# Bilinear field-pair interactions over embeddings, followed by a three-layer MLP

A Trainium2 kernel in raw Bass, and a series of changes to it. Each change is traced through the code, then its result is given.

The kernel handles 2048 samples in four chunks of 512 and takes 40 fields in ten groups of four. Most embeddings of the fields in `HOT_FIELDS` come from one-hot columns in `hot` multiplied by three bf16 parts of the table; the others are gathered into `rows` and transposed by the DVE, and both kinds end in `eT`. For each of 53 quads per chunk the PE's `transform` writes transformed embeddings to two of three bank pairs of `tps`, the DVE multiplies them with `eT` into one of three slots of `prods`, and the PE's `reduce` sums them into `zps`. ScalarE drains `zps` to `zs`, and the MLP of the previous chunk and the look-ups of the next are placed between quads by `SIDES`. Semaphores such as `t_filled`, `multiplied`, `reduced`, `z_drained` and `hot_used` order the engines.

## The inputs

The reference program's inputs, by name, type and shape:

~~~text
dense_ctx: float32 [2048, 16]
ids: int32 [2048, 40]
tbl_0: float32 [1000, 32]
tbl_1: float32 [1250, 32]
tbl_2: float32 [1000, 32]
tbl_3: float32 [12500, 32]
tbl_4: float32 [1000, 32]
tbl_5: float32 [125000, 32]
tbl_6: float32 [12500, 32]
tbl_7: float32 [1000, 32]
tbl_8: float32 [1000, 32]
tbl_9: float32 [12500, 32]
tbl_10: float32 [12500, 32]
tbl_11: float32 [1000, 32]
tbl_12: float32 [125000, 32]
tbl_13: float32 [1000, 32]
tbl_14: float32 [125000, 32]
tbl_15: float32 [1250, 32]
tbl_16: float32 [125000, 32]
tbl_17: float32 [1250, 32]
tbl_18: float32 [1000, 32]
tbl_19: float32 [1250, 32]
tbl_20: float32 [1000, 32]
tbl_21: float32 [125000, 32]
tbl_22: float32 [125000, 32]
tbl_23: float32 [1000, 32]
tbl_24: float32 [12500, 32]
tbl_25: float32 [125000, 32]
tbl_26: float32 [1000, 32]
tbl_27: float32 [12500, 32]
tbl_28: float32 [1250, 32]
tbl_29: float32 [12500, 32]
tbl_30: float32 [1250, 32]
tbl_31: float32 [1000, 32]
tbl_32: float32 [1000, 32]
tbl_33: float32 [1000, 32]
tbl_34: float32 [1000, 32]
tbl_35: float32 [1250, 32]
tbl_36: float32 [1000, 32]
tbl_37: float32 [1250, 32]
tbl_38: float32 [1000, 32]
tbl_39: float32 [1250, 32]
W_top1: float32 [796, 512]
b_top1: float32 [512]
W_top2: float32 [512, 256]
b_top2: float32 [256]
W_top3: float32 [256, 1]
L0_rec_W: float32 [780, 32, 32]
~~~

## The kernel

This version passes the check below.

~~~python
from contextlib import ExitStack
import numpy as np
import concourse.bass as bass
from concourse import mybir
F32 = mybir.dt.float32
BF16 = mybir.dt.bfloat16
I32 = mybir.dt.int32
I16 = mybir.dt.int16
ACT = mybir.ActivationFunctionType
ALU = mybir.AluOpType
PART = 128
BATCH, FIELDS, EMB, DENSE = 2048, 40, 32, 16
HID1, HID2 = 512, 256
CHUNK = 512
CHUNKS = BATCH // CHUNK
Q = PART // EMB
GROUPS = FIELDS // Q
GATHERS = CHUNK // EMB
PAIRS = FIELDS * (FIELDS - 1) // 2
PER_KT = EMB // Q
DENSE_ROW = Q * (PER_KT - 1)
M1, M2 = HID1 // PART, HID2 // PART
def plan_quads():
    def inside(g, rs):
        others = [q for q in range(Q) if q not in rs]
        return [(r, (g, g, tuple(sorted(rs[at + 1:] + others)))) for at, r in enumerate(rs)]
    def packed(a, b, c, d):
        a, b, c, d = inside(a, [0, 1, 2]), inside(b, [3, 0, 1]), inside(c, [2, 3, 0]), inside(d, [1, 2, 3])
        return [dict(a + b[:1]), dict(b[1:] + c[:2]), dict(c[2:] + d)]
    quads = []
    for g in range(1, GROUPS):
        quads += [{r: (g, c, tuple(range(Q))) for r in range(Q)} for c in range(g)]
        if g == 1:
            a, b = inside(0, [0, 1, 2]), inside(1, [2, 3, 0])
            quads += [dict(a[:2] + b[:2]), dict(a[2:] + b[2:])]
        elif (g - 1) % Q == 0:
            quads += packed(*range(g - Q + 1, g + 1))
    return quads
QUAD = plan_quads()
QUADS = len(QUAD)
TOTAL = CHUNKS * QUADS
KT = -(-QUADS // PER_KT)
assert QUADS % PER_KT < PER_KT and sum(len(qs) for quad in QUAD for _, _, qs in quad.values()) == PAIRS
def groups_of(n):
    return {g for entry in QUAD[n].values() for g in entry[:2]}
def first_quad(g):
    return next(n for n in range(QUADS) if g in groups_of(n))
def last_quad(g):
    return [n for n in range(QUADS) if g in groups_of(n)][-1]
def halves_of(n):
    halves = []
    for half in range(2):
        there = [(r, QUAD[n][r][1]) for r in (2 * half, 2 * half + 1) if r in QUAD[n]]
        if len(there) == 2 and there[0][1] == there[1][1]:
            halves.append([(there[0][1], there[0][0], there[1][0])])
        else:
            halves.append([(c, r, r) for r, c in there])
    assert all(halves)
    return halves
ROW_SLOTS, ET_SLOTS, PROD_SLOTS = 6, 13, 3
PAIR_BANKS = 3
TRANSPOSE_AHEAD = 2
LOADS = [(0, 3), (3, 10), (10, 21), (21, 36), (36, QUADS)]
SPLITS = [(0, 0), (0, 1), (1, 0), (1, 1), (2, 0), (2, 1)]
ROUNDS = [(0, 0), (0, 1), (1, 0), (1, 1), (2, 0), (2, 1)]
LAYERS = [(KT, M1), (M1, M2), (M2, 1)]
MLP_OUTS = M1 + M2 + 1
MLP_STEPS = [(layer_, m_, k_) for layer_, (ins_, outs_) in enumerate(LAYERS)
             for m_ in range(outs_) for k_ in range(ins_)]
def mlp_out(layer, m):
    return sum(outs for _, outs in LAYERS[:layer]) + m
HOT_ROWS = 1000
HOT_FIELDS = [0, 2, 4, 7, 8, 11, 13, 18, 20, 23, 26, 31]
PERM = HOT_FIELDS + [f for f in range(FIELDS) if f not in HOT_FIELDS]
HOT_GROUPS = len(HOT_FIELDS) // Q
HOT_COUNT = (3, 3, 2, 2)
HOTS = [(t, g) for t in range(CHUNKS) for g in range(HOT_COUNT[t])]
GATHERED = [(t, g) for t in range(CHUNKS) for g in range(HOT_COUNT[t], GROUPS)]
UNITS, PARTS_OF = 8, 3
HOT_SLOTS = 4
def batches(steps):
    tiles = {}
    for step in steps:
        tiles.setdefault(step[1:4], []).append(step)
    cut = []
    for tile in tiles.values():
        starts = list(range(0, len(tile) - 1, 2))
        cut += [tile[a:b] for a, b in zip(starts, starts[1:] + [len(tile)])]
    return cut
def plan_sides():
    sides = {at: [] for at in range(0, TOTAL, 2)}
    for u in range(UNITS):
        if u >= HOT_SLOTS:
            sides[0].append(("hot", 2, u))
    for t in range(CHUNKS):
        mlp = [("mlp", t - 1) + step for step in MLP_STEPS] if t > 0 else []
        ahead = [[[("hot", h, u)] for u in range(UNITS)] for h, (t_, _) in enumerate(HOTS) if t_ == t + 1]
        first = LAYERS[0][0] * LAYERS[0][1]
        work = batches(mlp[:first]) + sum(ahead[:1], []) + batches(mlp[first:]) + sum(ahead[1:], [])
        costs = [sum(SIDE_COST[item[0]] for item in block) for block in work]
        a, b = (t * QUADS + n for n in SIDE_QUADS[t > 0])
        cycles = [at for at in sides if a <= at < b]
        done = 0
        for cycle, at in enumerate(cycles):
            share = sum(costs) * (cycle + 1) / len(cycles)
            while done < len(work) and sum(costs[:done]) + costs[done] / 2 <= share:
                if sides[at] and work[done][0][0] == "mlp":
                    break
                sides[at] += work[done]
                done += 1
        assert done == len(work)
    return sides
SIDE_COST = {"mlp": 0.9, "hot": 0.82}
SIDE_QUADS = [(8, QUADS - 1), (3, QUADS - 1)]
SIDES = plan_sides()
def use_of(item):
    return ("hot", item[1]) if item[0] == "hot" else ("mlp", item[1], mlp_out(item[2], item[3]))
USES = list(dict.fromkeys([("hot", 0), ("hot", 1)] + [use_of(item) for at in SIDES for item in SIDES[at]]))
USE_BEFORE = dict(zip(USES[1:], USES))
FIRST_UNIT = {item[1]: at for at, items in SIDES.items() for item in items if item[0] == "hot" and item[2] == 0}
SHORTENED_AT = {at - 4: h for h, at in FIRST_UNIT.items() if h > 2}
assert len(SHORTENED_AT) == len(HOTS) - 3 and min(SHORTENED_AT) >= 0
def wait(engine, semaphore, count):
    if count > 0:
        engine.wait_ge(semaphore, count)
def hots_until(t, g):
    return sum(h <= (t, g) for h in HOTS)
def gathered_until(t, g):
    return sum(h <= (t, g) for h in GATHERED)
def first_of_sum(kt, r):
    return next(n for n in range(kt * PER_KT, QUADS) if r in QUAD[n])
def last_of_sum(kt, r):
    return [n for n in range(kt * PER_KT, min((kt + 1) * PER_KT, QUADS)) if r in QUAD[n]][-1]
def build(nc, ids, bases, table, hot_ids, hot_table, dense, wt, w1, b1, w2, b2, w3, out):
    ctx = ExitStack()
    with ctx:
        def sb(name, shape, dt=F32):
            return ctx.enter_context(nc.sbuf_tensor(name, shape, dt))
        def sem(name):
            return ctx.enter_context(nc.semaphore(name))
        weights = sb("weights", [PART, QUADS, PART])
        rows = sb("rows", [PART, ROW_SLOTS, CHUNK])
        eT = sb("eT", [PART, ET_SLOTS, CHUNK])
        prods = sb("prods", [PART, PROD_SLOTS, Q, CHUNK])
        zs = sb("zs", [PART, 2, KT, CHUNK])
        h1s = sb("h1s", [PART, M1, CHUNK])
        h2s = sb("h2s", [PART, M2, CHUNK])
        y_row = sb("y_row", [1, CHUNK])
        w1s = sb("w1s", [PART, KT, HID1])
        w2s = sb("w2s", [PART, M1, HID2])
        w3s = sb("w3s", [PART, M2])
        b1s = sb("b1s", [PART, M1])
        b2s = sb("b2s", [PART, M2])
        idx = sb("idx", [PART, GROUPS, CHUNKS, GATHERS], I32)
        base = sb("base", [PART, GROUPS], I32)
        dense_s = sb("dense_s", [DENSE, CHUNK])
        ids32 = sb("ids32", [PART, Q, CHUNK], I32)
        ids16 = sb("ids16", [PART, 2, Q, CHUNK], I16)
        code = sb("code", [PART, UNITS], I32)
        hot = sb("hot", [PART, HOT_SLOTS, Q, CHUNK], BF16)
        parts = sb("parts", [PART, HOT_GROUPS, PARTS_OF, Q * UNITS * EMB], BF16)
        select = sb("select", [PART, EMB + DENSE_ROW])
        place = sb("place", [DENSE, Q, EMB])
        tps = ctx.enter_context(nc.psum_tensor("tps", [PART, PAIR_BANKS, 2, CHUNK], F32))
        zps = ctx.enter_context(nc.psum_tensor("zps", [PART, CHUNK], F32))
        mlp_ps = ctx.enter_context(nc.psum_tensor("mlp_ps", [PART, CHUNK], F32))
        spare = zs[:, :, :, :].rearrange("p a k c -> p (a k c)")
        group_cols = Q * UNITS * EMB
        raw_parts = [spare[:, g * group_cols:(g + 1) * group_cols] for g in range(HOT_GROUPS)]
        spare_ids = spare[:, HOT_GROUPS * group_cols:HOT_GROUPS * group_cols + Q * CHUNK].bitcast(I32)
        wide_ids = [spare_ids if h == 1 else ids32[:, :, :].rearrange("p q c -> p (q c)") for h in range(len(HOTS))]
        between_banks = [mlp_ps[:, :]] * MLP_OUTS
        last_banks = [mlp_ps[:, :]] + [tps[:, at // 2, at % 2, :] for at in range(MLP_OUTS - 1)]
        ids_loaded = sem("ids_loaded")
        ids_based = sem("ids_based")
        rows_gathered = [sem(f"rows_gathered{s}") for s in range(ROW_SLOTS)]
        w_loaded = [sem(f"w_loaded{s}") for s in range(len(LOADS))]
        hot_ids_loaded = [sem(f"hot_ids_loaded{s}") for s in range(2)]
        hot_table_loaded = [sem(f"hot_table_loaded{g}") for g in range(HOT_GROUPS)]
        ids_short = sem("ids_short")
        rounded = sem("rounded")
        remainder = sem("remainder")
        hot_made = sem("hot_made")
        hot_used = sem("hot_used")
        hot_drained = sem("hot_drained")
        code_built = sem("code_built")
        consts_built = sem("consts_built")
        place_built = sem("place_built")
        mlp_loaded = sem("mlp_loaded")
        dense_loaded = sem("dense_loaded")
        transposed = sem("transposed")
        t_filled = sem("t_filled")
        multiplied = sem("multiplied")
        reduced = sem("reduced")
        z_drained = sem("z_drained")
        mlp_filled = sem("mlp_filled")
        mlp_drained = sem("mlp_drained")
        y_stored = sem("y_stored")
        gather_order = list(dict.fromkeys(g for _, g in GATHERED))
        def based_at(g):
            return gather_order.index(g) + 1
        def slot_free(engine, k):
            if k >= ET_SLOTS:
                t, g = divmod(k - ET_SLOTS, GROUPS)
                engine.wait_ge(multiplied, 2 * (t * QUADS + last_quad(g) + 1))
        def groups_there(engine, t, n):
            for g in sorted(groups_of(n)):
                if first_quad(g) == n and g < HOT_COUNT[t]:
                    engine.wait_ge(hot_drained, hots_until(t, g))
                elif first_quad(g) == n:
                    engine.wait_ge(transposed, gathered_until(t, g))
        block = ctx.enter_context(nc.Block())
        @block.sync
        def _(sp):
            def load_ids(h):
                t, g = HOTS[h]
                src = hot_ids[g, t].partition_broadcast(PART)
                sp.dma_start(wide_ids[h], src).then_inc(hot_ids_loaded[h % 2], 16)
            def load_dense(t):
                wait(sp, reduced, (t - 1) * QUADS + PER_KT * (KT - 1) + 1)
                sp.dma_start(dense_s[:, :], dense[:, t * CHUNK:(t + 1) * CHUNK]).then_inc(dense_loaded, 16)
            def load_weights(a, b):
                for (from_, to), loaded in list(zip(LOADS, w_loaded))[a:b]:
                    sp.dma_start(weights[:, from_:to, :], wt[:, from_:to, :]).then_inc(loaded, 16)
            def load_table(g):
                sp.dma_start(raw_parts[g], hot_table[:, g]).then_inc(hot_table_loaded[g], 16)
            sp.dma_start(idx[:], ids).then_inc(ids_loaded, 16)
            sp.dma_start(base[:], bases).then_inc(ids_loaded, 16)
            load_table(0)
            load_ids(0)
            load_table(1)
            load_ids(1)
            load_weights(0, 1)
            load_table(2)
            load_weights(1, 2)
            for t in range(CHUNKS):
                for h in range(2, len(HOTS)):
                    if max(0, HOTS[h][0] - 1) == t:
                        if h == 2:
                            sp.wait_ge(hot_made, UNITS)
                        else:
                            sp.wait_ge(ids_short, h)
                        load_ids(h)
                    if h == 2 and t == 0:
                        load_weights(2, len(LOADS))
                load_dense(t)
        @block.gpsimd
        def _(pool):
            pool.iota(code[:, :], pattern=[[1, UNITS]], base=0, channel_multiplier=UNITS).then_inc(code_built, 1)
            pool.memset(place[:, :, :], 0.0).then_inc(place_built, 1)
            pool.wait_ge(place_built, 1)
            pool.affine_select(out=place[:, :, DENSE_ROW:], in_=place[:, :, DENSE_ROW:], compare_op=ALU.not_equal,
                               fill=1.0, base=0, pattern=[[-Q, Q], [-1, Q]],
                               channel_multiplier=1).then_inc(place_built, 1)
            for k, (t, g) in enumerate(GATHERED):
                wait(pool, ids_based, based_at(g))
                wait(pool, transposed, k - ROW_SLOTS + 1)
                for m in range(GATHERS):
                    pool.indirect_dma_start(
                        rows[:, k % ROW_SLOTS, m * EMB:(m + 1) * EMB], None, table,
                        bass.IndirectOffsetOnAxis(ap=idx[:, g, t, m:m + 1], axis=0),
                    ).then_inc(rows_gathered[k % ROW_SLOTS], 16)
        @block.scalar
        def _(act):
            def split_at(g, part):
                return SPLITS.index((g, part)) + 1
            def drain_z(t, kt):
                act.wait_ge(reduced, t * QUADS + min((kt + 1) * PER_KT, QUADS))
                act.activation(zs[:, t % 2, kt, :], zps[:, :], ACT.Copy).then_inc(z_drained, 1)
            def drain_mlp(t, banks, layer, m):
                out_tile = mlp_out(layer, m)
                act.wait_ge(mlp_filled, t * MLP_OUTS + out_tile + 1)
                if layer < 2:
                    dst, bias = [(h1s, b1s), (h2s, b2s)][layer]
                    act.activation(dst[:, m, :], banks[out_tile], ACT.Relu,
                                   bias=bias[:, m:m + 1]).then_inc(mlp_drained, 1)
                else:
                    wait(act, y_stored, t * 16)
                    act.activation(y_row[:, :], banks[out_tile][0:1, :], ACT.Copy).then_inc(mlp_drained, 1)
                    act.wait_ge(mlp_drained, t * MLP_OUTS + MLP_OUTS)
                    act.dma_start(out[0:1, t * CHUNK:(t + 1) * CHUNK], y_row[:, :]).then_inc(y_stored, 16)
            def shorten(h):
                act.wait_ge(hot_ids_loaded[h % 2], 16 * (h // 2 + 1))
                wait(act, hot_made, (h - 1) * UNITS)
                act.activation(ids16[:, h % 2].rearrange("p q c -> p (q c)"), wide_ids[h],
                               ACT.Copy).then_inc(ids_short, 1)
            def round_part(g, part):
                if part == 0:
                    act.wait_ge(hot_table_loaded[g], 16)
                else:
                    act.wait_ge(remainder, split_at(g, part - 1))
                act.activation(parts[:, g, part, :], raw_parts[g], ACT.Copy).then_inc(rounded, 1)
            def drain_hot(h):
                t, g = HOTS[h]
                act.wait_ge(hot_used, (h + 1) * UNITS)
                slot_free(act, t * GROUPS + g)
                act.activation(eT[:, (t * GROUPS + g) % ET_SLOTS, :], mlp_ps[:, :], ACT.Copy).then_inc(hot_drained, 1)
            round_part(0, 0)
            round_part(0, 1)
            shorten(0)
            round_part(1, 0)
            shorten(1)
            round_part(1, 1)
            for dst, src in ((w1s, w1), (w2s, w2), (w3s, w3), (b1s, b1), (b2s, b2)):
                act.dma_start(dst[:], src).then_inc(mlp_loaded, 16)
            drain_hot(0)
            round_part(2, 0)
            shorten(2)
            drain_hot(1)
            round_part(2, 1)
            act.wait_ge(remainder, HOT_GROUPS * (PARTS_OF - 1))
            for at in range(0, TOTAL, 2):
                if at in SHORTENED_AT:
                    shorten(SHORTENED_AT[at])
                if at == QUADS // 2 * 2:
                    act.wait_ge(mlp_loaded, 16 * 5)
                for kind, *step in SIDES[at]:
                    if kind == "mlp":
                        t, layer, m, k = step
                        if k == LAYERS[layer][0] - 1:
                            drain_mlp(t, between_banks, layer, m)
                for summed in (at - 1, at):
                    if summed >= 0 and (summed % QUADS == QUADS - 1 or summed % QUADS % PER_KT == PER_KT - 1):
                        drain_z(summed // QUADS, summed % QUADS // PER_KT)
                for kind, *step in SIDES[at]:
                    if kind == "hot":
                        h, u = step
                        if u == UNITS - 1:
                            drain_hot(h)
            drain_z(CHUNKS - 1, KT - 1)
            for layer, (_, outs) in enumerate(LAYERS):
                for m in range(outs):
                    drain_mlp(CHUNKS - 1, last_banks, layer, m)
            act.wait_ge(y_stored, 16 * CHUNKS)
        @block.vector
        def _(dve):
            def rest(g, part):
                dve.wait_ge(rounded, ROUNDS.index((g, part)) + 1)
                if part == 1:
                    dve.wait_ge(remainder, SPLITS.index((g, 0)) + 1)
                dst = raw_parts[g] if part == 0 else parts[:, g, 2, :]
                dve.tensor_tensor(dst, raw_parts[g], parts[:, g, part, :], ALU.subtract).then_inc(remainder, 1)
            def make_unit(h, u):
                short = h > 0 or u >= 2
                if h == 0 and u == 0:
                    dve.wait_ge(hot_ids_loaded[0], 16)
                    dve.wait_ge(code_built, 1)
                elif u == (2 if h == 0 else 0):
                    dve.wait_ge(ids_short, h + 1)
                wait(dve, hot_used, h * UNITS + u - HOT_SLOTS + 1)
                dve.tensor_scalar(hot[:, (h * UNITS + u) % HOT_SLOTS], ids16[:, h % 2] if short else ids32[:, :, :],
                                  code[:, u:u + 1], None, ALU.is_equal).then_inc(hot_made, 1)
            def make_units_of(at):
                for kind, *step in SIDES[at]:
                    if kind == "hot":
                        make_unit(*step)
            def transpose(k):
                t, g = GATHERED[k]
                dve.wait_ge(rows_gathered[k % ROW_SLOTS], (k // ROW_SLOTS + 1) * (16 * GATHERS))
                slot_free(dve, t * GROUPS + g)
                dve.transpose(eT[:, (t * GROUPS + g) % ET_SLOTS, :], rows[:, k % ROW_SLOTS, :]).then_inc(transposed, 1)
            dve.wait_ge(ids_loaded, 32)
            for g in gather_order:
                group = idx[:, g].rearrange("p t m -> p (t m)")
                dve.tensor_tensor(group, group, base[:, g:g + 1].to_broadcast([PART, CHUNKS * GATHERS]),
                                  ALU.add).then_inc(ids_based, 1)
            dve.memset(select[:, :], 0.0).then_inc(consts_built, 1)
            dve.wait_ge(consts_built, 1)
            for q in range(Q):
                dve.memset(select[EMB * q:EMB * (q + 1), DENSE_ROW + q:DENSE_ROW + q + 1],
                           1.0).then_inc(consts_built, 1)
            rest(0, 0)
            for u in range(2):
                make_unit(0, u)
            rest(0, 1)
            for u in range(2, UNITS):
                make_unit(0, u)
                if u == 4:
                    rest(1, 0)
            rest(1, 1)
            for u in range(UNITS):
                make_unit(1, u)
            rest(2, 0)
            rest(2, 1)
            for u in range(HOT_SLOTS):
                make_unit(2, u)
            done = 0
            for at in range(TOTAL):
                t, n = divmod(at, QUADS)
                ahead = min(at + TRANSPOSE_AHEAD, TOTAL - 1)
                ahead = (ahead // QUADS, max(max(groups_of(n)) for n in range(ahead % QUADS + 1)))
                while done < len(GATHERED) and GATHERED[done] <= ahead:
                    transpose(done)
                    done += 1
                groups_there(dve, t, n)
                wait(dve, reduced, at - PROD_SLOTS + 1)
                for half, banks in enumerate(halves_of(n)):
                    pair = (2 * at + half) % PAIR_BANKS
                    dve.wait_ge(t_filled, 2 * at + half + 1)
                    for c, r, to in banks:
                        last = dve.tensor_tensor(prods[:, at % PROD_SLOTS, r:to + 1, :],
                                                 tps[:, pair, r % 2:to % 2 + 1, :],
                                                 eT[:, (t * GROUPS + c) % ET_SLOTS, :].unsqueeze(1).to_broadcast(
                                                     [PART, to - r + 1, CHUNK]),
                                                 ALU.mult)
                    last.then_inc(multiplied, 1)
                if at == 0:
                    make_units_of(0)
                elif at % 2 == 1 and at + 1 < TOTAL:
                    make_units_of(at + 1)
        @block.tensor
        def _(pe):
            def transform(at):
                t, n = divmod(at, QUADS)
                if t == 0 and n in [a for a, _ in LOADS]:
                    pe.wait_ge(w_loaded[[a for a, _ in LOADS].index(n)], 16)
                groups_there(pe, t, n)
                wait(pe, multiplied, 2 * at - 1)
                for half in range(2):
                    for r in (2 * half, 2 * half + 1):
                        if r in QUAD[n]:
                            part = slice(EMB * r, EMB * (r + 1))
                            slot = (t * GROUPS + QUAD[n][r][0]) % ET_SLOTS
                            last = pe.matmul(tps[:, (2 * at + half) % PAIR_BANKS, r % 2, :], weights[part, n, :],
                                             eT[part, slot, :], start=True, stop=True)
                    last.then_inc(t_filled, 1)
            def add_dense(t):
                pe.wait_ge(dense_loaded, 16 * (t + 1))
                if t == 0:
                    pe.wait_ge(place_built, 2)
                for r in range(Q):
                    pe.matmul(zps[EMB * r:EMB * (r + 1), :], place[:, r, :],
                              dense_s[:, :], start=True, stop=False)
            def reduce(at):
                t, n = divmod(at, QUADS)
                kt, slot = divmod(n, PER_KT)
                if slot == 0:
                    wait(pe, z_drained, t * KT + kt)
                    if kt == KT - 1:
                        add_dense(t)
                pe.wait_ge(multiplied, 2 * at + 2)
                for r in sorted(QUAD[n]):
                    off = DENSE_ROW - Q * slot
                    last = pe.matmul(zps[EMB * r:EMB * (r + 1), :], select[:, off:off + EMB],
                                     prods[:, at % PROD_SLOTS, r, :],
                                     start=kt < KT - 1 and n == first_of_sum(kt, r), stop=n == last_of_sum(kt, r))
                last.then_inc(reduced, 1)
            def bank_free(use):
                kind, *before = USE_BEFORE[use]
                if kind == "hot":
                    pe.wait_ge(hot_drained, before[0] + 1)
                else:
                    pe.wait_ge(mlp_drained, before[0] * MLP_OUTS + before[1] + 1)
            def look_up(h, u):
                t, g = HOTS[h]
                at = h * UNITS + u
                if u == 0 and h > 0:
                    bank_free(("hot", h))
                pe.wait_ge(hot_made, at + 1)
                for part in range(PARTS_OF):
                    if t == 0 and u == 0:
                        if part < 2:
                            pe.wait_ge(rounded, ROUNDS.index((g, part)) + 1)
                        else:
                            pe.wait_ge(remainder, SPLITS.index((g, 1)) + 1)
                    for q in range(Q):
                        col = (q * UNITS + u) * EMB
                        last = pe.matmul(mlp_ps[EMB * q:EMB * (q + 1), :], parts[:, g, part, col:col + EMB],
                                         hot[:, at % HOT_SLOTS, q, :], start=u == 0 and part == 0,
                                         stop=u == UNITS - 1 and part == PARTS_OF - 1)
                last.then_inc(hot_used, 1)
            def mlp(t, banks, layer, m, k):
                out_tile = mlp_out(layer, m)
                if k == 0 and banks is between_banks:
                    bank_free(("mlp", t, out_tile))
                if m == 0 and layer > 0:
                    pe.wait_ge(mlp_drained, t * MLP_OUTS + mlp_out(layer - 1, k) + 1)
                if layer == 0 and m == 0:
                    pe.wait_ge(z_drained, t * KT + k + 1)
                w = [w1s, w2s][layer][:, k, m * PART:(m + 1) * PART] if layer < 2 else w3s[:, k:k + 1]
                x = [zs[:, t % 2, k, :], h1s[:, k % M1, :], h2s[:, k % M2, :]][layer]
                dst = banks[out_tile] if layer < 2 else banks[out_tile][0:1, :]
                end = k == LAYERS[layer][0] - 1
                last = pe.matmul(dst, w, x, start=k == 0, stop=end)
                if end:
                    last.then_inc(mlp_filled, 1)
            for h in range(2):
                for u in range(UNITS):
                    look_up(h, u)
            pe.wait_ge(consts_built, 1 + Q)
            for at in range(0, TOTAL, 2):
                transform(at)
                if at == 0:
                    for u in range(HOT_SLOTS):
                        look_up(2, u)
                steps = [item for item in SIDES[at] if item[0] == "mlp"]
                if at == QUADS // 2 * 2:
                    pe.wait_ge(mlp_loaded, 16 * 5)
                for _, t, layer, m, k in steps:
                    mlp(t, between_banks, layer, m, k)
                if not steps and at > 0:
                    reduce(at - 1)
                transform(at + 1)
                if steps:
                    reduce(at - 1)
                reduce(at)
                for kind, *step in SIDES[at]:
                    if kind == "hot":
                        look_up(*step)
            reduce(TOTAL - 1)
            wait(pe, mlp_drained, (CHUNKS - 1) * MLP_OUTS)
            for layer, (ins, outs) in enumerate(LAYERS):
                for k in range(ins):
                    for m in range(outs):
                        mlp(CHUNKS - 1, last_banks, layer, m, k)
def kernel(**inputs):
    import concourse.bacc as bacc
    from concourse.bass_utils import run_bass_kernel_spmd
    x = {name: np.asarray(a) for name, a in inputs.items()}
    ids = x["ids"][:, PERM].reshape(CHUNKS, GATHERS, EMB, GROUPS, Q).transpose(4, 2, 3, 0, 1)
    ids = ids.reshape(PART, GROUPS, CHUNKS, GATHERS)
    tables = [x[f"tbl_{f}"] for f in range(FIELDS)]
    first = np.cumsum([0] + [len(a) for a in tables[:-1]], dtype=np.int32)
    bases = np.repeat(first[PERM].reshape(GROUPS, Q).T, EMB, axis=0)
    hot_ids = x["ids"][:, HOT_FIELDS].reshape(CHUNKS, CHUNK, HOT_GROUPS, Q).transpose(2, 0, 3, 1)
    hot_table = np.zeros((HOT_GROUPS, Q, PART * UNITS, EMB), tables[0].dtype)
    for at, f in enumerate(HOT_FIELDS):
        hot_table[at // Q, at % Q, :HOT_ROWS] = tables[f]
    hot_table = hot_table.reshape(HOT_GROUPS, Q, PART, UNITS * EMB).transpose(2, 0, 1, 3)
    number = {}
    for a in range(FIELDS):
        for b in range(a + 1, FIELDS):
            number[a, b] = len(number)
    w = x["L0_rec_W"]
    wt = np.zeros((Q, EMB, QUADS, Q, EMB), w.dtype)
    w1 = np.zeros((KT, PART, HID1), x["W_top1"].dtype)
    for n in range(QUADS):
        for r, (g, c, qs) in QUAD[n].items():
            for q in qs:
                a, b = PERM[c * Q + q], PERM[g * Q + r]
                k = number[min(a, b), max(a, b)]
                wt[r, :, n, q, :] = w[k].T if a < b else w[k]
                w1[n // PER_KT, EMB * r + Q * (n % PER_KT) + q] = x["W_top1"][k]
    for d in range(DENSE):
        w1[KT - 1, EMB * (d // Q) + DENSE_ROW + d % Q] = x["W_top1"][PAIRS + d]
    arrays = {
        "ids": ids,
        "bases": bases,
        "table": np.concatenate(tables),
        "hot_ids": hot_ids.reshape(HOT_GROUPS, CHUNKS, Q * CHUNK),
        "hot_table": hot_table.reshape(PART, HOT_GROUPS, Q * UNITS * EMB),
        "dense": x["dense_ctx"].T,
        "wt": wt.reshape(PART, QUADS, PART),
        "w1": w1.transpose(1, 0, 2),
        "b1": x["b_top1"].reshape(M1, PART).T,
        "w2": x["W_top2"].reshape(M1, PART, HID2).transpose(1, 0, 2),
        "b2": x["b_top2"].reshape(M2, PART).T,
        "w3": x["W_top3"].reshape(M2, PART).T,
    }
    arrays = {f"in_{name}": np.ascontiguousarray(a) for name, a in arrays.items()}
    nc = bacc.Bacc("TRN2", target_bir_lowering=False, num_devices=1)
    aps = {name: nc.dram_tensor(name, a.shape, mybir.dt.from_np(a.dtype), kind="ExternalInput").ap()
           for name, a in arrays.items()}
    out = nc.dram_tensor("out_y", (BATCH, 1), F32, kind="ExternalOutput").ap()
    build(nc, aps["in_ids"], aps["in_bases"], aps["in_table"], aps["in_hot_ids"],
          aps["in_hot_table"], aps["in_dense"], aps["in_wt"],
          aps["in_w1"], aps["in_b1"], aps["in_w2"], aps["in_b2"], aps["in_w3"], out.rearrange("b o -> o b"))
    r = run_bass_kernel_spmd(nc, [arrays], core_ids=[0])
    return r.results[0]["out_y"]
~~~

## The check

Each version is built for the chip and then run in the instruction-level simulator with its race detector on. The run must end, and the outputs must be finite and agree with the reference within bounds. A version can fail by a data race (a PSUM bank conflict among them), a semaphore race, a deadlock, NaN or inf, wrong values, a read of memory that it has not written, or a refusal by the build. The simulator fills memory that was never written with NaN and refuses most reads of bytes that still belong to an earlier tile.

## Change 1, to the kernel above

~~~diff
--- before.py
+++ after.py
@@ -131,6 +131,10 @@
     return next(n for n in range(kt * PER_KT, QUADS) if r in QUAD[n])
 def last_of_sum(kt, r):
     return [n for n in range(kt * PER_KT, min((kt + 1) * PER_KT, QUADS)) if r in QUAD[n]][-1]
+SIGNALS = [at for at in range(TOTAL)
+           if at % 2 == 0 or at % QUADS % PER_KT == PER_KT - 1 or at % QUADS == QUADS - 1]
+def summed_by(at):
+    return next(k for k, signal in enumerate(SIGNALS) if signal >= at) + 1
 def build(nc, ids, bases, table, hot_ids, hot_table, dense, wt, w1, b1, w2, b2, w3, out):
     ctx = ExitStack()
     with ctx:
@@ -217,7 +221,8 @@
                 src = hot_ids[g, t].partition_broadcast(PART)
                 sp.dma_start(wide_ids[h], src).then_inc(hot_ids_loaded[h % 2], 16)
             def load_dense(t):
-                wait(sp, reduced, (t - 1) * QUADS + PER_KT * (KT - 1) + 1)
+                if t > 0:
+                    sp.wait_ge(reduced, summed_by((t - 1) * QUADS + PER_KT * (KT - 1)))
                 sp.dma_start(dense_s[:, :], dense[:, t * CHUNK:(t + 1) * CHUNK]).then_inc(dense_loaded, 16)
             def load_weights(a, b):
                 for (from_, to), loaded in list(zip(LOADS, w_loaded))[a:b]:
@@ -265,7 +270,7 @@
             def split_at(g, part):
                 return SPLITS.index((g, part)) + 1
             def drain_z(t, kt):
-                act.wait_ge(reduced, t * QUADS + min((kt + 1) * PER_KT, QUADS))
+                act.wait_ge(reduced, summed_by(t * QUADS + min((kt + 1) * PER_KT, QUADS) - 1))
                 act.activation(zs[:, t % 2, kt, :], zps[:, :], ACT.Copy).then_inc(z_drained, 1)
             def drain_mlp(t, banks, layer, m):
                 out_tile = mlp_out(layer, m)
@@ -393,10 +398,11 @@
                     transpose(done)
                     done += 1
                 groups_there(dve, t, n)
-                wait(dve, reduced, at - PROD_SLOTS + 1)
+                if at >= PROD_SLOTS:
+                    dve.wait_ge(reduced, summed_by(at - PROD_SLOTS))
+                dve.wait_ge(t_filled, at + 1)
                 for half, banks in enumerate(halves_of(n)):
                     pair = (2 * at + half) % PAIR_BANKS
-                    dve.wait_ge(t_filled, 2 * at + half + 1)
                     for c, r, to in banks:
                         last = dve.tensor_tensor(prods[:, at % PROD_SLOTS, r:to + 1, :],
                                                  tps[:, pair, r % 2:to % 2 + 1, :],
@@ -423,7 +429,7 @@
                             slot = (t * GROUPS + QUAD[n][r][0]) % ET_SLOTS
                             last = pe.matmul(tps[:, (2 * at + half) % PAIR_BANKS, r % 2, :], weights[part, n, :],
                                              eT[part, slot, :], start=True, stop=True)
-                    last.then_inc(t_filled, 1)
+                last.then_inc(t_filled, 1)
             def add_dense(t):
                 pe.wait_ge(dense_loaded, 16 * (t + 1))
                 if t == 0:
@@ -444,7 +450,8 @@
                     last = pe.matmul(zps[EMB * r:EMB * (r + 1), :], select[:, off:off + EMB],
                                      prods[:, at % PROD_SLOTS, r, :],
                                      start=kt < KT - 1 and n == first_of_sum(kt, r), stop=n == last_of_sum(kt, r))
-                last.then_inc(reduced, 1)
+                if at in SIGNALS:
+                    last.then_inc(reduced, 1)
             def bank_free(use):
                 kind, *before = USE_BEFORE[use]
                 if kind == "hot":
~~~

The change raises `t_filled` once per quad instead of once per half, raises `reduced` only at the quads listed in `SIGNALS`, and recomputes the waits on both. Two things are to be checked: whether every `summed_by` count is raised by a `reduce` that the PE reaches without needing the waiting engine's next step, and whether `t_filled` at `at + 1` covers both halves of `tps` that the DVE reads.

`SIGNALS` holds every even `at` and each odd one that ends a sum, so `summed_by(at)` means reduce(at), or reduce(at + 1) for any other odd `at`. The DVE at quad X awaits `summed_by(X - 3)`, which needs no reduce beyond X - 2. On the PE, transform(X - 1) and reduce(X - 2) await `multiplied` at 2X - 3 and 2X - 2, both raised by the DVE's quad X - 2. An unlisted X - 3 ends no sum, so X - 2 opens none and awaits no `z_drained`. `drain_z` awaits a sum's last quad, always listed. `load_dense(2)` awaits reduce(102), and its data is first used in reduce(154). Each count is reachable.

After the half loop, `last` is the final matmul of half 1, which `assert all(halves)` keeps non-empty. The Trainium skill ("TensorE: Matmul & The Clock Gate") says matmuls complete in program order, so `at + 1` covers both halves. `multiplied` still rises per half, and 2at - 1 frees the two pairs that transform(at) writes.

Verdict: it passes the check.

Result: the version passed the check.

## Change 2, on top of change 1

~~~diff
--- before.py
+++ after.py
@@ -61,6 +61,7 @@
 PAIR_BANKS = 3
 TRANSPOSE_AHEAD = 2
 LOADS = [(0, 3), (3, 10), (10, 21), (21, 36), (36, QUADS)]
+HOT_BY_ACT = 1
 SPLITS = [(0, 0), (0, 1), (1, 0), (1, 1), (2, 0), (2, 1)]
 ROUNDS = [(0, 0), (0, 1), (1, 0), (1, 1), (2, 0), (2, 1)]
 LAYERS = [(KT, M1), (M1, M2), (M2, 1)]
@@ -125,6 +126,9 @@
         engine.wait_ge(semaphore, count)
 def hots_until(t, g):
     return sum(h <= (t, g) for h in HOTS)
+def made_until(h, u, by_act):
+    return sum((HOTS[h_][0] == HOT_BY_ACT) == by_act for h_ in range(len(HOTS)) for u_ in range(UNITS)
+               if (h_, u_) <= (h, u))
 def gathered_until(t, g):
     return sum(h <= (t, g) for h in GATHERED)
 def first_of_sum(kt, r):
@@ -161,6 +165,8 @@
         ids32 = sb("ids32", [PART, Q, CHUNK], I32)
         ids16 = sb("ids16", [PART, 2, Q, CHUNK], I16)
         code = sb("code", [PART, UNITS], I32)
+        minus_code = sb("minus_code", [PART, UNITS])
+        ones = sb("ones", [PART, 1])
         hot = sb("hot", [PART, HOT_SLOTS, Q, CHUNK], BF16)
         parts = sb("parts", [PART, HOT_GROUPS, PARTS_OF, Q * UNITS * EMB], BF16)
         select = sb("select", [PART, EMB + DENSE_ROW])
@@ -184,7 +190,10 @@
         ids_short = sem("ids_short")
         rounded = sem("rounded")
         remainder = sem("remainder")
-        hot_made = sem("hot_made")
+        hot_made_dve = sem("hot_made_dve")
+        hot_made_act = sem("hot_made_act")
+        codes_turned = sem("codes_turned")
+        distances = sem("distances")
         hot_used = sem("hot_used")
         hot_drained = sem("hot_drained")
         code_built = sem("code_built")
@@ -242,7 +251,7 @@
                 for h in range(2, len(HOTS)):
                     if max(0, HOTS[h][0] - 1) == t:
                         if h == 2:
-                            sp.wait_ge(hot_made, UNITS)
+                            sp.wait_ge(hot_made_dve, UNITS)
                         else:
                             sp.wait_ge(ids_short, h)
                         load_ids(h)
@@ -286,7 +295,8 @@
                     act.dma_start(out[0:1, t * CHUNK:(t + 1) * CHUNK], y_row[:, :]).then_inc(y_stored, 16)
             def shorten(h):
                 act.wait_ge(hot_ids_loaded[h % 2], 16 * (h // 2 + 1))
-                wait(act, hot_made, (h - 1) * UNITS)
+                if h >= 2 and HOTS[h - 2][0] != HOT_BY_ACT:
+                    act.wait_ge(hot_made_dve, made_until(h - 2, UNITS - 1, False))
                 act.activation(ids16[:, h % 2].rearrange("p q c -> p (q c)"), wide_ids[h],
                                ACT.Copy).then_inc(ids_short, 1)
             def round_part(g, part):
@@ -295,6 +305,15 @@
                 else:
                     act.wait_ge(remainder, split_at(g, part - 1))
                 act.activation(parts[:, g, part, :], raw_parts[g], ACT.Copy).then_inc(rounded, 1)
+            def make_unit(h, u):
+                if u == 0:
+                    act.wait_ge(ids_short, h + 1)
+                act.wait_ge(hot_used, h * UNITS + u - HOT_SLOTS + 1)
+                columns = hot[:, (h * UNITS + u) % HOT_SLOTS].rearrange("p q c -> p (q c)")
+                act.activation(columns, ids16[:, h % 2].rearrange("p q c -> p (q c)"), ACT.Abs,
+                               bias=minus_code[:, u:u + 1]).then_inc(distances, 1)
+                act.wait_ge(distances, made_until(h, u, True))
+                act.activation(columns, columns, ACT.Relu, scale=-1.0, bias=ones[:, 0:1]).then_inc(hot_made_act, 1)
             def drain_hot(h):
                 t, g = HOTS[h]
                 act.wait_ge(hot_used, (h + 1) * UNITS)
@@ -313,6 +332,10 @@
             shorten(2)
             drain_hot(1)
             round_part(2, 1)
+            act.wait_ge(code_built, 1)
+            act.activation(minus_code[:, :], code[:, :], ACT.Copy, scale=-1.0).then_inc(codes_turned, 1)
+            act.wait_ge(codes_turned, 1)
+            act.wait_ge(consts_built, 2 + Q)
             act.wait_ge(remainder, HOT_GROUPS * (PARTS_OF - 1))
             for at in range(0, TOTAL, 2):
                 if at in SHORTENED_AT:
@@ -332,6 +355,9 @@
                         h, u = step
                         if u == UNITS - 1:
                             drain_hot(h)
+                for kind, *step in SIDES.get(at + 2, []):
+                    if kind == "hot" and HOTS[step[0]][0] == HOT_BY_ACT:
+                        make_unit(*step)
             drain_z(CHUNKS - 1, KT - 1)
             for layer, (_, outs) in enumerate(LAYERS):
                 for m in range(outs):
@@ -354,10 +380,10 @@
                     dve.wait_ge(ids_short, h + 1)
                 wait(dve, hot_used, h * UNITS + u - HOT_SLOTS + 1)
                 dve.tensor_scalar(hot[:, (h * UNITS + u) % HOT_SLOTS], ids16[:, h % 2] if short else ids32[:, :, :],
-                                  code[:, u:u + 1], None, ALU.is_equal).then_inc(hot_made, 1)
+                                  code[:, u:u + 1], None, ALU.is_equal).then_inc(hot_made_dve, 1)
             def make_units_of(at):
                 for kind, *step in SIDES[at]:
-                    if kind == "hot":
+                    if kind == "hot" and HOTS[step[0]][0] != HOT_BY_ACT:
                         make_unit(*step)
             def transpose(k):
                 t, g = GATHERED[k]
@@ -374,6 +400,7 @@
             for q in range(Q):
                 dve.memset(select[EMB * q:EMB * (q + 1), DENSE_ROW + q:DENSE_ROW + q + 1],
                            1.0).then_inc(consts_built, 1)
+            dve.memset(ones[:, :], 1.0).then_inc(consts_built, 1)
             rest(0, 0)
             for u in range(2):
                 make_unit(0, u)
@@ -463,7 +490,10 @@
                 at = h * UNITS + u
                 if u == 0 and h > 0:
                     bank_free(("hot", h))
-                pe.wait_ge(hot_made, at + 1)
+                if t == HOT_BY_ACT:
+                    pe.wait_ge(hot_made_act, made_until(h, u, True))
+                else:
+                    pe.wait_ge(hot_made_dve, made_until(h, u, False))
                 for part in range(PARTS_OF):
                     if t == 0 and u == 0:
                         if part < 2:
~~~

The change has ScalarE build chunk 1's one-hot units in `hot` with an Abs and a Relu, and splits `hot_made` by engine. Two things are to be checked: whether every reader of `ids16[:, h % 2]` has finished before `shorten` overwrites that slot, and whether each `hot_used` count awaited in ScalarE's `make_unit` can be reached without work that ScalarE issues later.

`shorten(h)` overwrites the slot of group h - 2. For h = 2, 3, 4, 8 and 9 the DVE built that group, and `hot_made_dve` is awaited at 8, 16, 24, 32 and 40, its units through h - 2. For h = 5, 6 and 7 the readers are ScalarE's own Abs instructions, and `act.wait_ge(distances, made_until(h, u, True))` after each holds ScalarE until that read has finished. Group 3's last unit is built in step 18 and `shorten(5)` stands in step 34; groups 4 and 5 end in steps 34 and 48, and `shorten(6)` follows in chunk 1. Each slot is free.

`plan_sides` spreads the 24 units over even steps 8 to 50. A unit looked up in step P is built at the end of ScalarE's step P - 2 and awaits the look-up four units back: PE step 0 for the first four, step P - 6 or earlier for the rest. PE step X needs nothing that ScalarE issues after its drains of step X, which, like the units built in step X - 2, come before that wait. Every count is reached.

Verdict: it passes the check.

Result: the version passed the check.

## Change 3, to the kernel above

~~~diff
--- before.py
+++ after.py
@@ -423,7 +423,7 @@
                             slot = (t * GROUPS + QUAD[n][r][0]) % ET_SLOTS
                             last = pe.matmul(tps[:, (2 * at + half) % PAIR_BANKS, r % 2, :], weights[part, n, :],
                                              eT[part, slot, :], start=True, stop=True)
-                    last.then_inc(t_filled, 1)
+                last.then_inc(t_filled, 1)
             def add_dense(t):
                 pe.wait_ge(dense_loaded, 16 * (t + 1))
                 if t == 0:
~~~

The change moves the `t_filled` increment in `transform` out of the loop over halves, so that it fires once per quad. Two things are to be checked: whether `t_filled` reaches each count `2 * at + half + 1` for which the DVE waits, and whether the PE's wait on `multiplied` at `2 * at - 1` can be met at every `transform`.

`dve.wait_ge(t_filled, 2 * at + half + 1)` asks for two counts per quad, 424 over the 212 quads, while `transform` now raises `t_filled` once per quad, 212 in all. Quad 0 still passes. transform(0) makes the count 1, the DVE multiplies half 0 and raises `multiplied` to 1, and that admits transform(1), which makes `t_filled` 2. Half 1 of quad 0 takes that count, `multiplied` becomes 2, and reduce(0) and the look-ups of `SIDES[0]` complete. For quad 1, half 0, the DVE then asks for 3, and the count stands at 2.

The next increment belongs to transform(2). Its `wait(pe, multiplied, 2 * at - 1)` asks for 3, and `multiplied` stands at 2. The third count comes only from the DVE's half 0 of quad 1, which is the instruction held behind `t_filled`. The PE waits for the DVE and the DVE for the PE. ScalarE's `drain_z(0, 0)` needs `reduced` at 8, and only reduce(0) has raised it, so ScalarE stops as well.

Verdict: it deadlocks.

Result: the version deadlocked.

~~~text
DeadlockException: Deadlock detected!
simulate(): machine quiescent with 36 timeline(s) still parked — deadlock:
  core 0 I-1626: parked on SemWait { wait: SyncWait { sync_type: semaphore, id: 132, ant_name: Some("reduced"), wait_mode: sem_ge_imm, wait_value: Some(8), wait_reg: None }, receive_overhead_ns: 8 }
  core 0 I-1628: parked on DeviceAcquire { device: Engine { engine: Activation, component: WAIT_STAGE }, role: OTHER, parts: DeviceParts { mask: 65535, mode: 0 } }
  core 0 I-1630: parked on DeviceAcquire { device: Engine { engine: Activation, component: WAIT_STAGE }, role: OTHER, parts: DeviceParts { mask: 65535, mode: 0 } }
  core 0 I-1874: parked on SemWait { wait: SyncWait { sync_type: semaphore, id: 130, ant_name: Some("t_filled"), wait_mode: sem_ge_imm, wait_value: Some(3), wait_reg: None }, receive_overhead_ns: 7 }
[cut]
~~~
